# A change to a kernel

A Trainium2 kernel in raw Bass. Each change is traced through the code before it is run; then its result is given, and at the end why.

## The kernel

This version passes the check below. Parts that the changes do not touch are left out, as marked.

~~~python
from contextlib import ExitStack
import concourse.bass as bass
from concourse import mybir
F32 = mybir.dt.float32
F32R = mybir.dt.float32r
I32 = mybir.dt.int32
U32 = mybir.dt.uint32
U8 = mybir.dt.uint8
ACT = mybir.ActivationFunctionType
ALU = mybir.AluOpType
AX_X = mybir.AxisListType.X
P = 128
EPS = 1e-5
MASKED = -1000000000.0
NEG_HUGE = -3.0e38
def at(i, n=1):
    return bass.ds(i, n)
def wait(eng, sem, value):
    if isinstance(value, int) and value <= 0:
        return
    eng.wait_ge(sem, value)
def decoder_kernel(nc, io, dims):
    B, S, D, S2, DI, NST, TAPS, E, HF = dims
    KD = D // P
    KI = DI // P
    T = S // P
    G = B * T
    KC = -(-S2 // P)
    S2_LAST = S2 - (KC - 1) * P
    CH = -(-S2 // 4)
    CHUNKS = [(c * CH, min(S2, (c + 1) * CH)) for c in range(4)]
    KH = -(-HF // P)
    H_LAST = HF - (KH - 1) * P
    HH = HF // 2
    NT = (2 * B * S + E * (P - 1)) // P
    ffn_sorted = nc.dram_tensor("ffn_sorted", [NT * P, D], F32).ap()
    xn3_dram = nc.dram_tensor("xn3_dram", [G * P, D], F32).ap()
    b_dram = nc.dram_tensor("b_dram", [B, NST * S], F32).ap()
    top = ExitStack()
    with top:
        def sem(name):
            return top.enter_context(nc.semaphore(name))
        def buf(ctx, name, shape, dt=F32):
            return ctx.enter_context(nc.sbuf_tensor(name, shape, dt))
        x_all = buf(top, "x_all", [P, G, D])
        ident = buf(top, "ident", [P, P])
# ... lines 47 to 49 left out
STEADY = {
# ... lines 51 to 67 left out
FILL = {
# ... lines 69 to 74 left out
FIRST = {
# ... lines 76 to 82 left out
LAST = {
# ... lines 84 to 94 left out
DRAIN = {
# ... lines 96 to 106 left out
def mixer_phase(nc, io, dims, env, sem, buf):
    B, S, D, S2, DI, NST, TAPS, E, HF = dims
    KD, KI, T, KC = env["KD"], env["KI"], env["T"], env["KC"]
    S2_LAST, CHUNKS = env["S2_LAST"], env["CHUNKS"]
    x_all, ident, scores = env["x_all"], env["ident"], env["scores"]
    xn3_dram, b_dram, NT = (env[k] for k in ("xn3_dram", "b_dram", "NT"))
    STEPS = KI * NST
    NPT = -(-KC // 4)
    NAV = -(-KC // 2)
    NB = 4
    HS = 8
    DS = 2
    QCH = len(CHUNKS)
    with ExitStack() as ctx:
        def sb(name, shape, dt=F32):
            return buf(ctx, name, shape, dt)
        def ps(name):
            return ctx.enter_context(nc.psum_tensor(name, [P, 512], F32))
# ... lines 125 to 174 left out
        CONV_BANKS = (pm[1], pm[0], pm[1], pm[0])
        RES_BANKS = (pm[1], pm[0], pm[1], pm[0])
        DT_BANKS = (pm[1], pm[0], pm[0], pm[0])
        xn_m = sim[:, 1, 0:T * D].rearrange("p (t d) -> p t d", t=T)
        XN = (xn_m, xn, xn)
# ... lines 180 to 193 left out
        LN = [{k: sem(f"ln{i}_{k}") for k in ("stat", "mv", "var", "log", "r0", "newton", "xn", "tr", "xT")}
              for i in range(3)]
        XNT = (xnT_m, xnT_a, xnT_a)
        LN_BANKS = (pm, pa, pa)
        def rows(b, t):
            return x_all[:, b * T + t, :]
        def of_row(t, b, j):
            return t[:, (b % 2) * KI + j, :]
        def ln_statistics(dve, i, b):
            s, (stat, mv, var, log, r, tmp) = LN[i], ln_buf[i]
            for t in range(T):
                nc.vector.bn_stats(stat[:, t, :], rows(b, t)).then_inc(s["stat"], 1)
            dve.wait_ge(s["stat"], b * T + T)
            for t in range(T):
                nc.vector.bn_aggr(mv[:, t, :], stat[:, t, :]).then_inc(s["mv"], 1)
            dve.wait_ge(s["mv"], b * T + T)
            nc.vector.tensor_scalar(var[:], mv[:, :, 1], EPS, None, ALU.add).then_inc(s["var"], 1)
        def ln_root(act, i, b):
            s, (stat, mv, var, log, r, tmp) = LN[i], ln_buf[i]
            act.wait_ge(s["var"], b + 1)
            nc.scalar.activation(log[:], var[:], ACT.Ln).then_inc(s["log"], 1)
            act.wait_ge(s["log"], b + 1)
            nc.scalar.activation(r[:], log[:], ACT.Exp, scale=-0.5).then_inc(s["r0"], 1)
        def ln_normalise(dve, i, b):
# ... lines 218 to 227 left out
            for t in range(T):
                nc.vector.tensor_scalar(XN[i][:, t, :], rows(b, t), mv[:, t, 0:1], r[:, t:t + 1],
                                        ALU.subtract, ALU.mult).then_inc(s["xn"], 1)
        def ln_transpose(pe, i, b, k):
            for t in range(T):
                pe.wait_ge(LN[i]["xn"], b * T + t + 1)
                last = nc.tensor.transpose(LN_BANKS[i][k][:, t * P:(t + 1) * P], XN[i][:, t, k * P:(k + 1) * P], ident[:])
            last.then_inc(LN[i]["tr"], 1)
        def ln_evacuate(act, i, b):
            for k in range(KD):
                act.wait_ge(LN[i]["tr"], b * KD + k + 1)
                nc.scalar.copy(XNT[i][:, k, :], LN_BANKS[i][k][:]).then_inc(LN[i]["xT"], 1)
        with nc.Block() as block:
            @block.sync
            def _(sp):
# ... lines 243 to 258 left out
                sp.dma_start(env["ffn_sorted"].rearrange("(n p) d -> p n d", p=P),
                             zeros.unsqueeze(1).to_broadcast([P, NT, D])).then_inc(res_st, 16)
                def context(b):
                    wait(sp, av_mm, b * T)
                    wait(sp, s_mm, b * QCH * T)
                    wait(sp, ctx_ld, b * 48)
                    full = (KC - 1) * P
                    sp.dma_start(ctx_t[:], io["ctxT"][b].rearrange("(k p) s -> p k s", p=P)).then_inc(ctx_ld, 16)
                    sp.dma_start(ctx_n[:, 0:KC - 1, :], io["ctx"][b, 0:full, :].rearrange(
                        "(c p) d -> p c d", p=P)).then_inc(ctx_ld, 16)
                    sp.dma_start(ctx_n[0:S2_LAST, KC - 1, :], io["ctx"][b, full:S2, :]).then_inc(ctx_ld, 16)
                def load_mask(b, q):
                    wait(sp, pick_ok, b * QCH * T + QCH * (q - 1))
                    wait(sp, mask_ld, 16 * (b * T + q))
                    sp.dma_start(mask[:, q % 2, 0:S2], io["mask"][b, q * P:(q + 1) * P, :]).then_inc(mask_ld, 16)
                def store_b(b):
                    sp.wait_ge(b_ev, b + 1)
                    sp.dma_start(b_dram[b].rearrange("(n s) -> n s", n=NST), b_row).then_inc(b_st, 16)
                def load_b(b, c):
                    sp.wait_ge(b_st, 16 * (b + 1))
                    n = NST // NB
                    wait(sp, u_ok, b * STEPS - NST + n * (c + 1))
                    wait(sp, b_ld, 16 * (b * NB + c))
                    sp.dma_start(b_all[:, c * n:(c + 1) * n, :], b_dram[at(b), c * n * S:(c + 1) * n * S].to_broadcast(
                        (P, n * S)).rearrange("p (n s) -> p n s", n=n)).then_inc(b_ld, 16)
                def store_tokens(b):
                    for t in range(T):
                        sp.wait_ge(LN[2]["xn"], b * T + t + 1)
                        sp.dma_start(xn3_dram[at(b * S + t * P, P), :], xn[:, t, :]).then_inc(tok_st, 16)
                store_b(0)
                for c in range(NB):
# ... lines 290 to 316 left out
            def _(pool):
# ... lines 318 to 324 left out
                pool.dma_start(w_g[:], io["w_gT"].rearrange("(k p) e -> p k e", p=P)).then_inc(wa_ld, 16)
                nc.gpsimd.memset(ident[:], 0.0).then_inc(id_zero, 1)
                nc.gpsimd.memset(ones, 1.0).then_inc(ones_ok, 1)
                nc.gpsimd.memset(zeros, 0.0).then_inc(zero_ok, 1)
# ... lines 329 to 331 left out
                def times_x(b, j):
                    pool.wait_ge(dt_ok, b * KI + j + 1)
                    wait(pool, yg_ok, b * KI + j - 1)
                    nc.gpsimd.tensor_tensor(dtx[:, j % 2, :], dt_[:, j % 2, :], of_row(xs, b, j), ALU.mult).then_inc(dtx_ok, 1)
                def body(b, scan, inp, att_, when):
                    a, m = b - 1, b + 1
                    for i in range(STEPS):
                        j, n = divmod(i, NST)
                        if scan:
# ... lines 341 to 344 left out
                            if n == 0:
                                pool.wait_ge(dtx_ok, b * KI + j + 1)
                            wait(pool, scan_ok, b * STEPS + i - 1)
                            nc.gpsimd.tensor_tensor(u[:, i % 2, :], dtx[:, j % 2, :], b_all[:, n, :],
                                                    ALU.mult).then_inc(u_ok, 1)
# ... lines 350 to 378 left out
            def _(act):
                def exp_and_ln():
                    nc.scalar.preload_act_table_set("natural_log_exp_and_others")
                exp_and_ln()
                def softplus(b, j):
                    act.wait_ge(dt_mm, b * KI + j + 1)
                    wait(act, dt_ok, b * KI + j)
                    if j == 0:
                        act.wait_ge(b_st, 16 * (b + 1))
                    z, e, n = DT_BANKS[j], dt_[:, j % 2, :], 3 * (b * KI + j)
                    nc.scalar.activation(e, z[:], ACT.Abs, bias=b_dt[:, j:j + 1]).then_inc(sp_step, 1)
                    nc.scalar.activation(sp_pos[:], z[:], ACT.Relu, bias=b_dt[:, j:j + 1]).then_inc(pos_ok, 1)
                    act.wait_ge(sp_step, n + 1)
                    nc.scalar.activation(e, e, ACT.Exp, scale=-1.0).then_inc(sp_step, 1)
                    act.wait_ge(sp_step, n + 2)
                    nc.scalar.activation(e, e, ACT.Ln, bias=1.0).then_inc(sp_step, 1)
                def copy_sums(b, j):
                    act.wait_ge(sum_ok, b * STEPS + NST * (j + 1))
                    nc.scalar.copy(dtx[:, j % 2, :], ysum[:]).then_inc(yT_ok, 1)
                def silus(m):
                    act.wait_ge(conv_step, (TAPS - 1) * (m * KI + KI))
                    for j in range(KI):
                        nc.scalar.activation(of_row(xs, m, j), of_row(xs, m, j), ACT.Silu).then_inc(silu_ok, 1)
                    act.wait_ge(res_ev, m * KI + KI)
                    for j in range(KI):
                        nc.scalar.activation(of_row(gate, m, j), of_row(gate, m, j), ACT.Silu).then_inc(res_ok, 1)
                    exp_and_ln()
                def body(b, scan, inp, att_, when):
                    a, m = b - 1, b + 1
                    exp_and_ln()
                    for i in range(STEPS):
                        j, n = divmod(i, NST)
                        if scan:
                            if i == 0 and not att_:
                                act.wait_ge(a_ok, 1)
                            if n == 0:
                                act.wait_ge(dt_ok, b * KI + j + 1)
                            wait(act, scan_ok, b * STEPS + i - DS + 1)
                            nc.scalar.activation(da[i % DS][:], dt_[:, j % 2, :], ACT.Exp,
                                                 scale=a_neg[:, j, n:n + 1]).then_inc(da_ok, 1)
# ... lines 419 to 425 left out
                        if inp:
# ... lines 427 to 439 left out
                            for k in range(KI):
                                if i == when["res_copy"][k]:
                                    act.wait_ge(res_mm, m * KI + k + 1)
                                    if att_:
                                        act.wait_ge(yg_ok, a * KI + k + 1)
                                    nc.scalar.copy(of_row(gate, m, k), RES_BANKS[k][:]).then_inc(res_ev, 1)
                            if i == when["silu"]:
                                silus(m)
                            if i == when["b_copy"]:
                                act.wait_ge(b_mm, m + 1)
                                if scan:
                                    act.wait_ge(dt_ok, b * KI + KI)
                                nc.scalar.copy(b_row, pm[1][0:NST, :]).then_inc(b_ev, 1)
                            if not scan and i == when["a_exp"]:
                                act.wait_ge(w_ld, 16 * 6)
# ... lines 455 to 457 left out
                        if att_:
# ... lines 459 to 468 left out
                            for q in range(T):
# ... lines 470 to 485 left out
                                if i == when["av_copy"][q]:
                                    act.wait_ge(av_mm, a * T + q + 1)
                                    if q:
                                        act.wait_ge(o_mm, a * T + q)
                                    nc.scalar.copy(attT[:], pv[:, 0:D].rearrange("p (k m) -> p k m", k=KD)).then_inc(av_ok, 1)
                            if i == when["ln_f_root"]:
                                ln_root(act, 2, a)
# ... lines 493 to 501 left out
            def _(dve):
                def set_up_biases():
                    dve.wait_ge(ones_ok, 1)
                    dve.wait_ge(wa_ld, 16 * 9)
                    for k in range(KD):
                        nc.vector.tensor_scalar(bk_b[:, k, :], ones, b_qkv[:, 1, k:k + 1], None, ALU.mult).then_inc(bias_b, 1)
                        nc.vector.tensor_scalar(bv_b[:, k, :], ones, b_qkv[:, 2, k:k + 1], None, ALU.mult).then_inc(bias_b, 1)
# ... lines 509 to 521 left out
                def convolve(m, j):
                    x_ps, n = CONV_BANKS[j], (TAPS - 1) * (m * KI + j)
                    if isinstance(m, int) and m == 0:
                        dve.wait_ge(wi_ld, 48)
                    dve.wait_ge(tap_ok, m * KI + j + 1)
                    for s in range(1, TAPS):
                        if s > 1:
                            dve.wait_ge(conv_step, n + s - 1)
                        tail = of_row(xs, m, j)[:, s:S]
                        nc.vector.scalar_tensor_tensor(
                            out=tail, in0=x_ps[:, 0:S - s], scalar=w_conv[:, j, TAPS - 1 - s:TAPS - s],
                            in1=tail, op0=ALU.mult, op1=ALU.add).then_inc(conv_step, 1)
                def add_softplus(b, j):
                    dve.wait_ge(pos_ok, b * KI + j + 1)
                    dve.wait_ge(sp_step, 3 * (b * KI + j + 1))
                    nc.vector.tensor_tensor(dt_[:, j % 2, :], sp_pos[:], dt_[:, j % 2, :], ALU.add).then_inc(dt_ok, 1)
                def read_out(b, j):
                    dve.wait_ge(back_mm, b * KI + j + 1)
                    nc.vector.scalar_tensor_tensor(out=dtx[:, j % 2, :], in0=of_row(xs, b, j), scalar=d_skip[:, j:j + 1],
                                                   in1=ysum[:], op0=ALU.mult, op1=ALU.add).then_inc(y_ok, 1)
                    dve.wait_ge(y_ok, b * KI + j + 1)
                    if isinstance(b, int) and b == 0 and j == 0:
                        dve.wait_ge(res_st, 16)
                        dve.wait_ge(res_st, 16)
                    dve.wait_ge(res_ok, b * KI + j + 1)
                    nc.vector.tensor_tensor(yg[:, j, :], dtx[:, j % 2, :], of_row(gate, b, j), ALU.mult).then_inc(yg_ok, 1)
                def pick(a, q, c):
                    lo, hi = CHUNKS[c]
                    if c == 0:
                        dve.wait_ge(inv_ok, a * T + q + 1)
                    dve.wait_ge(s_mm, a * QCH * T + QCH * q + c + 1)
                    nc.vector.copy_predicated(sim[:, q % 2, lo:hi], mask[:, q % 2, lo:hi], pa[c % 2][:, 0:hi - lo]).then_inc(pick_ok, 1)
                def maximum(a, q):
                    dve.wait_ge(pick_ok, a * QCH * T + QCH * (q + 1))
                    nc.vector.reduce_max(row_max[:, q:q + 1], sim[:, q % 2, :], AX_X).then_inc(max_ok, 1)
                    dve.wait_ge(max_ok, a * T + q + 1)
                    nc.vector.tensor_scalar(row_max[:, q:q + 1], row_max[:, q:q + 1], -1.0, None,
                                            ALU.mult).then_inc(nmax_ok, 1)
                def body(b, scan, inp, att_, when):
                    a, m = b - 1, b + 1
                    for i in range(STEPS):
                        j, n = divmod(i, NST)
                        if scan:
                            dve.wait_ge(da_ok, b * STEPS + i + 1)
                            dve.wait_ge(u_ok, b * STEPS + i + 1)
                            wait(dve, sum_ok, b * STEPS + i - HS + 1)
                            nc.vector.tensor_tensor_scan(h[:, i % HS, :], da[i % DS][:], u[:, i % 2, :], 0.0,
                                                         ALU.mult, ALU.add).then_inc(scan_ok, 1)
# ... lines 570 to 602 left out
                        if att_:
# ... lines 604 to 606 left out
                            if i == when["ln_a_norm"]:
                                wait(dve, tok_st, 16 * T * a)
                                ln_normalise(dve, 1, a)
                            if i == when["row_const"]:
# ... lines 611 to 644 left out
            def _(pe):
                def set_up():
# ... lines 647 to 665 left out
                    last.then_inc(setup_mm, 1)
                def project_in(m, j, k, bank, done):
                    last = nc.tensor.matmul(bank[:], w_in[:, k, j * P:(j + 1) * P], xnT_m[:, k, :],
                                            start=k == 0, stop=k == KD - 1)
                    if k == KD - 1:
                        last.then_inc(done, 1)
                def project_dt(b, j, k):
                    last = nc.tensor.matmul(DT_BANKS[j][:], w_dt[:, k, j * P:(j + 1) * P], of_row(xs, b, k),
                                            start=k == 0, stop=k == KI - 1)
                    if k == KI - 1:
                        last.then_inc(dt_mm, 1)
                def sum_state(b, i):
                    if i % NST == 0:
                        wait(pe, y_ok, b * KI + i // NST)
                    pe.wait_ge(scan_ok, b * STEPS + i + 1)
                    n = i % NST
                    for t in range(T):
                        last = nc.tensor.matmul(ysum[:, t * P:(t + 1) * P], h[:, i % HS, t * P:(t + 1) * P], ident[:],
                                                is_transpose=True, start=n == 0 and t == 0, stop=n == NST - 1 and t == T - 1)
                    last.then_inc(sum_ok, 1)
                def turn_sums(b, j):
                    pe.wait_ge(yT_ok, b * KI + j + 1)
                    for t in range(T):
                        last = nc.tensor.transpose(ysum[:, t * P:(t + 1) * P], dtx[:, j % 2, t * P:(t + 1) * P], ident[:])
                    last.then_inc(back_mm, 1)
                def sum_states(b, i, scan, att_, when):
                    def summed(n):
                        return max(0, min(2 * (n - when["y_turn"] - 1), n))
# ... lines 694 to 778 left out
                def attention(a, i, scan, inp, when):
                    b = a + 1
                    for t in range(T):
                        if i == when["out_proj"][t]:
                            if t == 0:
                                pe.wait_ge(yg_ok, a * KI + KI)
                                wait(pe, LN[2]["xT"], a * KD)
                            for j in range(KI):
                                last = nc.tensor.matmul(pa[t // 2][:, t % 2 * D:t % 2 * D + D], yg[:, j, t * P:(t + 1) * P],
# ... lines 788 to 792 left out
                    if i == when["query_const"]:
                        pe.wait_ge(LN[1]["xT"], a * KD + KD)
                        wait(pe, r_ok, a)
                        for t in range(T):
                            for k in range(KD):
# ... lines 798 to 863 left out
                    for t in range(T):
                        if i == when["router"][t]:
                            if t == 0:
                                pe.wait_ge(LN[2]["xT"], a * KD + KD)
                            for k in range(KD):
                                last = nc.tensor.matmul(pv[:, t * E:(t + 1) * E], xnT_a[:, k, t * P:(t + 1) * P],
                                                        w_g[:, k, :], start=k == 0, stop=k == KD - 1)
                            if t == T - 1:
                                last.then_inc(r_mm, 1)
                def body(b, scan, inp, att_, when):
                    for i in range(STEPS):
                        if scan or att_ and i < NST:
                            sum_states(b, i, scan, att_, when)
                        if att_:
                            attention(b - 1, i, scan, inp, when)
                        if scan:
                            mamba_rest(b, i, inp, att_, when)
                        if inp:
                            mamba_in(b, i, scan, att_, when)
# ... lines 883 to 886 left out
                body(B - 1, True, False, True, LAST)
                body(B, False, False, True, DRAIN)
def routed_ffn_phase(nc, io, dims, env, sem, buf):
    B, S, D, S2, DI, NST, TAPS, E, HF = dims
    KD, G, KH, H_LAST, HH, NT = (env[k] for k in ("KD", "G", "KH", "H_LAST", "HH", "NT"))
    x_all, ident, scores = env["x_all"], env["ident"], env["scores"]
    ffn_sorted, xn3_dram = env["ffn_sorted"], env["xn3_dram"]
    NGU = KD * HF
    NW = 2 * NGU + KH * D
    PARTS = ((0, 2 * NGU), (2 * NGU, NW))
    COLS = NT + NT % 2
    LOOP = NT + 2
    with ExitStack() as ctx:
        def sb(name, shape, dt=F32):
            return buf(ctx, name, shape, dt)
        w_raw = sb("w_raw", [P, 2, NW])
        w_hi = sb("w_hi", [P, 2 * NW], F32R)
        w_lo = sb("w_lo", [P, 2 * NW], F32R)
        tok_in = sb("tok_in", [P, 2, D])
        tok = sb("tok", [P, NT, D])
        tokT_hi = sb("tokT_hi", [P, 2, KD * P], F32R)
        tokT_lo = sb("tokT_lo", [P, 2, KD * P], F32R)
        act_ = sb("act_", [P, HF])
        hid = sb("hid", [P, 2, HF])
        hidT_hi = sb("hidT_hi", [P, KH, P], F32R)
        hidT_lo = sb("hidT_lo", [P, KH, P], F32R)
        y_sb = sb("y_sb", [P, 2, D])
        tri = sb("tri", [P, P])
        ones = sb("ones2", [P, P])
        iot = sb("iot", [P, P], I32)
        iot_f = sb("iot_f", [P, P])
        num = sb("num", [P, G], I32)
        num_f = sb("num_f", [P, G])
        q_i = sb("q_i", [P, 2, G], I32)
        q_f = sb("q_f", [P, 2, G])
        r_f = sb("r_f", [P, 2, G])
# ... lines 923 to 948 left out
        y_two = tok[:, 0:G, :]
        place_row = w_lo[:, NW:NW + 2 * G * P].rearrange("p (k g m) -> p k g m", k=2, g=G)
        place_tile = w_lo[:, 0:2 * G * COLS].rearrange("p (k g t) -> p k g t", k=2, g=G)
        hot_tile = tok[:].rearrange("p i d -> p (i d)")[:, 0:2 * G * COLS].rearrange("p (k g t) -> p k g t", k=2, g=G)
        tile_end = sb("tile_end", [1, E + 4], I32)
        silu_scrap = sb("silu_scrap", [P, 1])
        pool_scrap2 = sb("pool_scrap2", [P, 16])
        def ps(name, n=512):
            return ctx.enter_context(nc.psum_tensor(name, [P, n], F32))
        ps_g = [ps("ps_g0"), ps("ps_g1")]
        ps_u = [ps("ps_u0"), ps("ps_u1")]
        ps_x, ps_h0, ps_h1, ps_y = ps("ps_x"), ps("ps_h0"), ps("ps_h1"), ps("ps_y")
        iota_ok, tri_zero, tri_ok, one_ok = (sem(n) for n in ("iota_ok", "tri_zero", "tri_ok", "one_ok"))
        step, mask_ok, rank_mm, pos_ok2, tab_ok = (sem(n) for n in ("step", "mask_ok", "rank_mm", "pos_ok2", "tab_ok"))
        tile_hot, row_hot, id_mm, id_ok = (sem(n) for n in ("tile_hot", "row_hot", "id_mm", "tok_id_ok"))
        out_st = sem("out_st")
        first_ld, wts_ld = ([sem(f"{n}{p}") for p in range(2)] for n in ("first_ld", "wts_ld"))
        w_pad, hi_ok, w_ok = sem("w_pad"), sem("hi_ok"), sem("w_ok")
        tile_ld, y_st = ([sem(f"{n}{p}") for p in range(2)] for n in ("tile_ld", "y_st"))
        PAIRS = 4
        tok_ld = [sem(f"tok_ld{n}") for n in range(PAIRS)]
        AHEAD = 4
        def so_far(i, p):
            return i * 8 + 16 - 8 * p
        x_mm, xT_hi, xT_lo, gu_mm, silu2_ok, hid_ok, h_mm, hT_hi, hT_lo, y_mm, y_ok2 = (
            sem(n) for n in ("x_mm", "xT_hi", "xT_lo", "gu_mm", "silu2_ok", "hid_ok", "h_mm", "hT_hi", "hT_lo", "y_mm",
                             "y_ok2"))
        low_ld, up_ld, comb = sem("low_ld"), [sem(f"up_ld{g}") for g in range(G // 2)], sem("comb")
        low_part, low_in, low_in2 = sem("low_part"), sem("low_in"), sem("low_in2")
        BY_POOL = G // 2
        def load_expert(eng, e, p, done):
            w, full, last = w_raw[:, p, :], (KH - 1) * P, NW - D
            for n, src in enumerate((io["w1T"], io["w2T"])):
                eng.dma_start(w[:, n * NGU:(n + 1) * NGU].rearrange("p (k h) -> p k h", k=KD),
                              src[at(e)].rearrange("a (k p) h -> p (a k) h", p=P)).then_inc(done, 16)
            eng.dma_start(w[:, 2 * NGU:last].rearrange("p (c d) -> p c d", d=D),
                          io["w3T"][at(e), 0:full, :].rearrange("a (c p) d -> p (a c) d", p=P)).then_inc(done, 16)
            eng.dma_start(w[0:H_LAST, last:NW], io["w3T"][at(e), full:HF, :].rearrange("a p d -> p (a d)")
                          ).then_inc(done, 16)
        def gathered(i):
            return 32 * (i // (2 * PAIRS) + 1) - (16 if i == NT - 1 and NT % 2 else 0)
        def reload(eng, e, p, done):
            eng.wait_ge(w_ok, 2 * e + 2)
            load_expert(eng, e + 2, p, done)
        with nc.Block() as block:
            @block.sync
            def _(sp):
                load_expert(sp, 0, 0, first_ld[0])
                load_expert(sp, 1, 1, first_ld[1])
                def load(i, q):
                    come = gathered(i) if isinstance(i, int) else (i - q) * (16 // PAIRS) + 32
                    sp.wait_ge(tok_ld[q // 2], come)
                    sp.dma_start(tok_in[:, q % 2, :], tok[:, at(i), :].rearrange("p a d -> p (a d)")
                                 ).then_inc(tile_ld[q % 2], 16)
                def store(i, p):
                    sp.wait_ge(y_ok2, i + 1)
                    sp.dma_start(ffn_sorted[at(i * P, P), :], y_sb[:, p, :]).then_inc(y_st[p], 16)
                for e in range(2):
                    reload(sp, e, e, first_ld[e])
                def store_and_load(i, q):
                    store(i, q % 2)
                    load(i + AHEAD, (q + AHEAD) % GROUP)
                GROUP = 2 * PAIRS
                LAST = (NT - AHEAD) // GROUP * GROUP
# ... lines 1013 to 1025 left out
            def _(pool):
# ... lines 1027 to 1036 left out
                def split(e, p):
                    for n, (lo, hi) in enumerate(PARTS):
                        nc.gpsimd.tensor_copy(w_hi[:, p * NW + lo:p * NW + hi], w_raw[:, p, lo:hi]).then_inc(hi_ok, 1)
                        pool.wait_ge(hi_ok, 2 * e + n + 1)
                        take_wait()
                        nc.gpsimd.tensor_tensor(w_lo[:, p * NW + lo:p * NW + hi], w_raw[:, p, lo:hi],
                                                w_hi[:, p * NW + lo:p * NW + hi].bitcast(F32), ALU.subtract).then_inc(w_ok, 1)
                taken = [0]
                def take_wait():
                    k = taken[0] % 16
                    nc.gpsimd.tensor_tensor(pool_scrap2[:, k:k + 1], ident[:, 0:1], ident[:, 0:1], ALU.mult)
                    taken[0] += 1
                def next_expert(e, p, loaded, count):
                    last_tile = pool.value_load(tile_end[0:1, at(e - 2)], min_val=1, max_val=NT)
                    pool.wait_ge(y_mm, last_tile)
                    take_wait()
                    pool.wait_ge(loaded, count)
                    take_wait()
                    split(e, p)
                pool.wait_ge(id_ok, 1)
                for i in range(NT):
                    if i % 2 == 0 and i >= 2 * PAIRS:
                        pool.wait_ge(tok_ld[i // 2 % PAIRS], gathered(i - 2 * PAIRS))
                    pool.indirect_dma_start(tok[:, i, :], None, xn3_dram,
                                            bass.IndirectOffsetOnAxis(ap=tok_id[:, i:i + 1], axis=0)
                                            ).then_inc(tok_ld[i // 2 % PAIRS], 16)
                pool.wait_ge(tab_ok, 1)
                for p in range(2):
                    next_expert(2 + p, p, first_ld[p], 128)
                    reload(pool, 2 + p, p, wts_ld[p])
                with pool.Fori(2, E // 2 - 1) as j:
                    for p in range(2):
                        next_expert(2 * j + p, p, wts_ld[p], 64 * (j - 1))
                        reload(pool, 2 * j + p, p, wts_ld[p])
                for p in range(2):
                    next_expert(E - 2 + p, p, wts_ld[p], 64 * (E // 2 - 2))
                def fetch(y, k, done):
                    for g in range(G):
                        pool.indirect_dma_start(y[:, g, :], None, ffn_sorted,
                                                bass.IndirectOffsetOnAxis(ap=pos[:, k, g:g + 1], axis=0)).then_inc(done(g), 16)
                def stored(n):
                    for p in range(2):
                        stores = pool.value_load(tile_end[0:1, E + 2 * p + n:E + 2 * p + n + 1], min_val=1, max_val=NT)
                        pool.wait_ge(y_st[p], stores * 16)
                        take_wait()
                pool.wait_ge(pos_ok2, 1)
                stored(0)
                fetch(y_one, 0, lambda g: low_ld)
# ... lines 1085 to 1091 left out
                fetch(y_two, 1, lambda g: up_ld[g // 2])
            @block.scalar
            def _(act):
                def round_tokens(i, p):
                    act.wait_ge(x_mm, i + 1)
                    wait(act, gu_mm, 2 * (i - 1))
                    nc.scalar.copy(tokT_hi[:, p, :], ps_x[:, 0:KD * P]).then_inc(xT_hi, 1)
                def silu(i):
                    for c in range(2):
                        act.wait_ge(gu_mm, 2 * i + c + 1)
                        wait(act, hid_ok, 2 * (i - 1) + c + 1)
                        nc.scalar.activation(act_[:, c * HH:(c + 1) * HH], ps_g[c][:, 0:HH], ACT.Silu).then_inc(silu2_ok, 1)
                def round_hidden(i):
                    act.wait_ge(h_mm, 2 * i + 2)
                    wait(act, y_mm, i)
                    nc.scalar.copy(hidT_hi[:, 0:4, :], ps_h0[:].rearrange("p (c m) -> p c m", c=4)).then_inc(hT_hi, 1)
                    nc.scalar.copy(hidT_hi[:, 4:KH - 1, :], ps_h1[:, 0:(KH - 5) * P].rearrange("p (c m) -> p c m", m=P)
                                   ).then_inc(hT_hi, 1)
                    nc.scalar.copy(hidT_hi[0:H_LAST, KH - 1, :], ps_h1[0:H_LAST, (KH - 5) * P:(KH - 4) * P]).then_inc(hT_hi, 1)
                act.wait_ge(w_pad, 1)
                for p in range(2):
                    act.wait_ge(first_ld[p], 64)
                    for lo, hi in PARTS:
                        nc.scalar.copy(w_hi[:, p * NW + lo:p * NW + hi], w_raw[:, p, lo:hi]).then_inc(hi_ok, 1)
                nc.scalar.activation(silu_scrap[:], ident[:, 0:1], ACT.Silu)
                round_tokens(0, 0)
                round_tokens(1, 1)
                silu(0)
                def pair(i):
                    for k in range(2):
                        round_hidden(i + k - 1)
                        round_tokens(i + k + 1, k)
                        silu(i + k)
                pair(1)
# ... lines 1126 to 1132 left out
                round_hidden(NT - 1)
            @block.vector
            def _(dve):
                count = [0]
                def chain(ins):
                    ins.then_inc(step, 1)
                    count[0] += 1
                    dve.wait_ge(step, count[0])
                def over_e(t):
                    return t.unsqueeze(2).to_broadcast([P, G, E])
                def over_g(t):
                    return t.unsqueeze(1).to_broadcast([P, G, E])
                nc.vector.memset(w_raw[H_LAST:P, :, NW - D:NW], 0.0).then_inc(w_pad, 1)
                dve.wait_ge(w_pad, 1)
                for part in (hidT_hi, hidT_lo):
                    nc.vector.tensor_copy(part[H_LAST:P, KH - 1, :], w_raw[H_LAST:P, 0, NW - D:NW - D + P]).then_inc(w_pad, 1)
                dve.wait_ge(iota_ok, 2)
                chain(nc.vector.tensor_copy(num_f[:], num[:]))
                chain(nc.vector.tensor_copy(iot_f[:], iot[:]))
                chain(nc.vector.tensor_copy(cnt_f[:], iot[:, 0:E]))
                chain(nc.vector.tensor_scalar(rev[:], cnt_f[:], -1.0, float(E), ALU.mult, ALU.add))
                chain(nc.vector.tensor_copy(tile_id[:], iot[0:1, 0:LOOP]))
                chain(nc.vector.tensor_copy(rest[:], scores[:]))
                for k in range(2):
                    chain(nc.vector.reduce_max(w_top[:, k, :], rest[:], AX_X))
                    chain(nc.vector.tensor_tensor(eq[:], rest[:], over_e(w_top[:, k, :]), ALU.is_equal))
                    chain(nc.vector.tensor_tensor(eq[:], eq[:], over_g(rev[:]), ALU.mult))
                    chain(nc.vector.reduce_max(km[:], eq[:], AX_X))
# ... lines 1161 to 1166 left out
                dve.wait_ge(one_ok, 3)
                chain(nc.vector.tensor_copy(tot[:], ps_u[0][:, 0:G * E].rearrange("p (g e) -> p e g", e=E)))
                flat = "p e g -> p (e g)"
                chain(nc.vector.tensor_tensor_scan(inc[:].rearrange(flat), seg[:].rearrange(flat), tot[:].rearrange(flat),
                                                   0.0, ALU.mult, ALU.add))
                chain(nc.vector.tensor_tensor(tot[:], inc[:], tot[:], ALU.subtract))
                chain(nc.vector.tensor_tensor(slot[:], ps_g[0][:, 0:G * E].rearrange("p (g e) -> p g e", e=E),
                                              tot[:].rearrange("p e g -> p g e"), ALU.add))
# ... lines 1175 to 1197 left out
                for k in range(2):
                    hot = [P, G, COLS]
                    chain(nc.vector.tensor_tensor(hot_tile[:, k], iot_f[:, 0:COLS].unsqueeze(1).to_broadcast(hot),
                                                  q_f[:, k, :].unsqueeze(2).to_broadcast(hot), ALU.is_equal))
                    nc.vector.tensor_tensor(place_tile[:, k, :, :], hot_tile[:, k],
                                            num_f[:].unsqueeze(2).to_broadcast(hot), ALU.mult).then_inc(tile_hot, 1)
                    for g in range(0, G, G // 2):
                        hot_r = [P, G // 2, P]
                        nc.vector.tensor_tensor(place_row[:, k, g:g + G // 2, :], iot_f[:].unsqueeze(1).to_broadcast(hot_r),
                                                r_f[:, k, g:g + G // 2].unsqueeze(2).to_broadcast(hot_r), ALU.is_equal
                                                ).then_inc(row_hot, 1)
                for k in range(2):
# ... lines 1210 to 1214 left out
                shape = [1, LOOP, E]
                chain(nc.vector.tensor_tensor(ge[:], tile_id[:].unsqueeze(2).to_broadcast(shape),
                                              tend[0:1, :].unsqueeze(1).to_broadcast(shape), ALU.is_ge))
                chain(nc.vector.reduce_sum(tile_e[:], ge[:], AX_X))
                chain(nc.vector.tensor_scalar(tile_e[:], tile_e[:], float(E - 1), None, ALU.min))
                chain(nc.vector.tensor_copy(tile_end[:, 0:E], tend[0:1, :]))
                chain(nc.vector.tensor_scalar(tile_end[:, E:E + 2], tend[0:1, E - 2:E], 1.0, None, ALU.add))
                chain(nc.vector.tensor_copy(tile_end[:, E + 2:E + 4], tend[0:1, E - 2:E]))
                chain(nc.vector.tensor_scalar(tile_end[:, E:E + 4], tile_end[:, E:E + 4], 1, None, ALU.arith_shift_right))
                nc.vector.tensor_copy(tile_expert[:], tile_e[:]).then_inc(tab_ok, 1)
                def multiply(i, p):
                    for c in range(2):
                        dve.wait_ge(silu2_ok, 2 * i + c + 1)
                        wait(dve, h_mm, 2 * (i - 1))
                        nc.vector.tensor_tensor(hid[:, p, c * HH:(c + 1) * HH], act_[:, c * HH:(c + 1) * HH],
                                                ps_u[c][:, 0:HH], ALU.mult).then_inc(hid_ok, 1)
                def rest_of_tokens(i, p):
                    dve.wait_ge(xT_hi, i + 1)
                    wait(dve, gu_mm, 2 * (i - 1))
                    nc.vector.tensor_tensor(tokT_lo[:, p, :], ps_x[:, 0:KD * P], tokT_hi[:, p, :].bitcast(F32),
                                            ALU.subtract).then_inc(xT_lo, 1)
                def rest_of_hidden(i):
                    for k, (c, n, rows_in, bank) in enumerate(((0, 4, P, ps_h0), (4, KH - 5, P, ps_h1), (KH - 1, 1, H_LAST, ps_h1))):
                        dve.wait_ge(hT_hi, 3 * i + (1 if k == 0 else 3))
                        wait(dve, y_mm, i)
                        col = c % 4 * P if k < 2 else (KH - 5) * P
                        nc.vector.tensor_tensor(hidT_lo[0:rows_in, c:c + n, :],
                                                bank[0:rows_in, col:col + n * P].rearrange("p (c m) -> p c m", m=P),
                                                hidT_hi[0:rows_in, c:c + n, :].bitcast(F32), ALU.subtract).then_inc(hT_lo, 1)
                def evacuate(i, p):
                    dve.wait_ge(y_mm, i + 1)
                    wait(dve, y_st[p], so_far(i - 2, p))
                    nc.vector.tensor_copy(y_sb[:, p, :], ps_y[:, 0:D]).then_inc(y_ok2, 1)
                def split_rest(e):
                    for n, (lo, hi) in enumerate(PARTS):
                        dve.wait_ge(hi_ok, 2 * e + n + 1)
                        nc.vector.tensor_tensor(w_lo[:, e * NW + lo:e * NW + hi], w_raw[:, e, lo:hi],
                                                w_hi[:, e * NW + lo:e * NW + hi].bitcast(F32), ALU.subtract).then_inc(w_ok, 1)
                split_rest(0)
                rest_of_tokens(0, 0)
                rest_of_tokens(1, 1)
                multiply(0, 0)
                split_rest(1)
                def pair(i):
                    for k in range(2):
                        rest_of_hidden(i + k - 1)
                        rest_of_tokens(i + k + 1, k)
                        multiply(i + k, 1 - k)
                        evacuate(i + k - 1, k)
# ... lines 1264 to 1288 left out
            def _(pe):
# ... lines 1290 to 1293 left out
                nc.tensor.matmul(ps_g[0][:, 0:G * E], tri[:], both[:].rearrange(flat), start=True, stop=True)
                nc.tensor.matmul(ps_u[0][:, 0:G * E], ones[:], both[:].rearrange(flat), start=True, stop=True).then_inc(rank_mm, 1)
                for k in range(2):
                    pe.wait_ge(tile_hot, k + 1)
# ... lines 1298 to 1304 left out
                def expert(i):
                    return pe.value_load(tile_expert[0:1, at(i)], min_val=0, max_val=E - 1)
                def transpose_tokens(i, p):
                    if isinstance(i, int) and i < AHEAD:
                        pe.wait_ge(tok_ld[i // 2 % PAIRS], gathered(i))
                        x = tok[:, i, :]
                    else:
                        pe.wait_ge(tile_ld[p], so_far(i - AHEAD, p))
                        x = tok_in[:, p, :]
                    wait(pe, xT_lo, i)
                    for k in range(KD):
                        last = nc.tensor.transpose(ps_x[:, k * P:(k + 1) * P], x[:, k * P:(k + 1) * P], ident[:])
                    last.then_inc(x_mm, 1)
                def gate_up(i, p):
                    e = expert(i)
                    pe.wait_ge(w_ok, 2 * e + 1)
                    pe.wait_ge(xT_lo, i + 1)
                    parts = ((tokT_hi, w_hi), (tokT_hi, w_lo), (tokT_lo, w_hi))
                    for c in range(2):
                        wait(pe, hid_ok, 2 * (i - 1) + c + 1)
                        for out, first in ((ps_g[c], c * HH), (ps_u[c], NGU + c * HH)):
                            for k in range(KD):
                                for n, (x, w) in enumerate(parts):
                                    last = nc.tensor.matmul(out[:, 0:HH], x[:, p, k * P:(k + 1) * P],
                                                            w[:, at(e % 2 * NW + (first + k * HF), HH)],
                                                            start=k == 0 and n == 0, stop=k == KD - 1 and n == 2)
                        last.then_inc(gu_mm, 1)
                def transpose_hidden(i, p):
                    pe.wait_ge(hid_ok, 2 * i + 2)
                    wait(pe, hT_lo, 3 * i)
                    for c in range(4):
                        last = nc.tensor.transpose(ps_h0[:, c * P:(c + 1) * P], hid[:, p, c * P:(c + 1) * P], ident[:])
                    last.then_inc(h_mm, 1)
                    for c in range(4, KH):
                        n = P if c < KH - 1 else H_LAST
                        last = nc.tensor.transpose(ps_h1[0:n, (c - 4) * P:(c - 3) * P], hid[:, p, c * P:c * P + n], ident[:])
                    last.then_inc(h_mm, 1)
                def down(i):
                    e = expert(i)
                    pe.wait_ge(w_ok, 2 * e + 2)
                    wait(pe, y_ok2, i)
                    pe.wait_ge(hT_lo, 3 * i + 3)
                    parts = ((hidT_hi, w_hi), (hidT_hi, w_lo), (hidT_lo, w_hi))
                    for c in range(KH):
                        for n, (x, w) in enumerate(parts):
                            last = nc.tensor.matmul(ps_y[:, 0:D], x[:, c, :],
                                                    w[:, at(e % 2 * NW + (2 * NGU + c * D), D)],
                                                    start=c == 0 and n == 0, stop=c == KH - 1 and n == 2)
                    last.then_inc(y_mm, 1)
                pe.wait_ge(w_pad, 3)
                transpose_tokens(0, 0)
                transpose_tokens(1, 1)
                gate_up(0, 0)
                def pair(i):
                    for k in range(2):
                        transpose_hidden(i + k - 1, k)
                        transpose_tokens(i + k + 1, k)
                        gate_up(i + k, 1 - k)
                        down(i + k - 1)
                pair(1)
                with pe.Fori(3, NT - 2, 2) as i:
                    pair(i)
# ... lines 1367 to 1375 left out
def kernel(x, ctx_1024, mask_BxSxS2_bk1, L0_attn_W_in, L0_attn_W_conv, L0_attn_b_conv, L0_attn_W_x, L0_attn_W_dt,
# ... lines 1377 to 1381 left out
    def lay(a, *axes):
        a = np.asarray(a)
        return np.ascontiguousarray(a.transpose(axes) if axes else a)
    def columns(a):
        return lay(np.asarray(a).reshape(-1, P), 1, 0)
    B, S, D = x.shape
    S2 = ctx_1024.shape[1]
    DI, NST = L0_attn_A_log.shape
    TAPS = L0_attn_W_conv.shape[2]
    E, HF, _ = L0_ffn_W1.shape
# ... lines 1392 to 1414 left out
    io = {k: nc.dram_tensor(f"in_{k}", a.shape, mybir.dt.from_np(a.dtype), kind="ExternalInput").ap()
          for k, a in arrays.items()}
    io["out"] = nc.dram_tensor("out", [B * S, D], F32, kind="ExternalOutput").ap()
# ... lines 1418 to 1421 left out
~~~

## The check

Each version is built for the chip and then run in the instruction-level simulator with its race detector on. The run must end, and the outputs must be finite and agree with the reference within bounds. A version can fail by a data race, a semaphore race, a deadlock, NaN or inf, wrong values, a read of memory that it has not written, or a refusal by the build. The simulator fills memory that was never written with NaN and refuses most reads of bytes that still belong to an earlier tile.

## Change 1, to the kernel above

~~~diff
--- before.py
+++ after.py
@@ -896,6 +896,7 @@
     PARTS = ((0, 2 * NGU), (2 * NGU, NW))
     COLS = NT + NT % 2
     LOOP = NT + 2
+    WLD = 16 * 5
     with ExitStack() as ctx:
         def sb(name, shape, dt=F32):
             return buf(ctx, name, shape, dt)
@@ -963,7 +964,7 @@
         tile_hot, row_hot, id_mm, id_ok = (sem(n) for n in ("tile_hot", "row_hot", "id_mm", "tok_id_ok"))
         out_st = sem("out_st")
         first_ld, wts_ld = ([sem(f"{n}{p}") for p in range(2)] for n in ("first_ld", "wts_ld"))
-        w_pad, hi_ok, w_ok = sem("w_pad"), sem("hi_ok"), sem("w_ok")
+        hi_ok, w_ok = sem("hi_ok"), sem("w_ok")
         tile_ld, y_st = ([sem(f"{n}{p}") for p in range(2)] for n in ("tile_ld", "y_st"))
         PAIRS = 4
         tok_ld = [sem(f"tok_ld{n}") for n in range(PAIRS)]
@@ -983,8 +984,9 @@
                               src[at(e)].rearrange("a (k p) h -> p (a k) h", p=P)).then_inc(done, 16)
             eng.dma_start(w[:, 2 * NGU:last].rearrange("p (c d) -> p c d", d=D),
                           io["w3T"][at(e), 0:full, :].rearrange("a (c p) d -> p (a c) d", p=P)).then_inc(done, 16)
-            eng.dma_start(w[0:H_LAST, last:NW], io["w3T"][at(e), full:HF, :].rearrange("a p d -> p (a d)")
-                          ).then_inc(done, 16)
+            for half in range(2):
+                eng.dma_start(w[half * H_LAST:(half + 1) * H_LAST, last:NW],
+                              io["w3T"][at(e), full:HF, :].rearrange("a p d -> p (a d)")).then_inc(done, 16)
         def gathered(i):
             return 32 * (i // (2 * PAIRS) + 1) - (16 if i == NT - 1 and NT % 2 else 0)
         def reload(eng, e, p, done):
@@ -1062,14 +1064,14 @@
                                             ).then_inc(tok_ld[i // 2 % PAIRS], 16)
                 pool.wait_ge(tab_ok, 1)
                 for p in range(2):
-                    next_expert(2 + p, p, first_ld[p], 128)
+                    next_expert(2 + p, p, first_ld[p], 2 * WLD)
                     reload(pool, 2 + p, p, wts_ld[p])
                 with pool.Fori(2, E // 2 - 1) as j:
                     for p in range(2):
-                        next_expert(2 * j + p, p, wts_ld[p], 64 * (j - 1))
+                        next_expert(2 * j + p, p, wts_ld[p], WLD * (j - 1))
                         reload(pool, 2 * j + p, p, wts_ld[p])
                 for p in range(2):
-                    next_expert(E - 2 + p, p, wts_ld[p], 64 * (E // 2 - 2))
+                    next_expert(E - 2 + p, p, wts_ld[p], WLD * (E // 2 - 2))
                 def fetch(y, k, done):
                     for g in range(G):
                         pool.indirect_dma_start(y[:, g, :], None, ffn_sorted,
@@ -1105,12 +1107,10 @@
                     act.wait_ge(h_mm, 2 * i + 2)
                     wait(act, y_mm, i)
                     nc.scalar.copy(hidT_hi[:, 0:4, :], ps_h0[:].rearrange("p (c m) -> p c m", c=4)).then_inc(hT_hi, 1)
-                    nc.scalar.copy(hidT_hi[:, 4:KH - 1, :], ps_h1[:, 0:(KH - 5) * P].rearrange("p (c m) -> p c m", m=P)
+                    nc.scalar.copy(hidT_hi[:, 4:KH, :], ps_h1[:, 0:(KH - 4) * P].rearrange("p (c m) -> p c m", m=P)
                                    ).then_inc(hT_hi, 1)
-                    nc.scalar.copy(hidT_hi[0:H_LAST, KH - 1, :], ps_h1[0:H_LAST, (KH - 5) * P:(KH - 4) * P]).then_inc(hT_hi, 1)
-                act.wait_ge(w_pad, 1)
                 for p in range(2):
-                    act.wait_ge(first_ld[p], 64)
+                    act.wait_ge(first_ld[p], WLD)
                     for lo, hi in PARTS:
                         nc.scalar.copy(w_hi[:, p * NW + lo:p * NW + hi], w_raw[:, p, lo:hi]).then_inc(hi_ok, 1)
                 nc.scalar.activation(silu_scrap[:], ident[:, 0:1], ACT.Silu)
@@ -1142,10 +1142,6 @@
                     return t.unsqueeze(2).to_broadcast([P, G, E])
                 def over_g(t):
                     return t.unsqueeze(1).to_broadcast([P, G, E])
-                nc.vector.memset(w_raw[H_LAST:P, :, NW - D:NW], 0.0).then_inc(w_pad, 1)
-                dve.wait_ge(w_pad, 1)
-                for part in (hidT_hi, hidT_lo):
-                    nc.vector.tensor_copy(part[H_LAST:P, KH - 1, :], w_raw[H_LAST:P, 0, NW - D:NW - D + P]).then_inc(w_pad, 1)
                 dve.wait_ge(iota_ok, 2)
                 chain(nc.vector.tensor_copy(num_f[:], num[:]))
                 chain(nc.vector.tensor_copy(iot_f[:], iot[:]))
@@ -1234,13 +1230,16 @@
                     nc.vector.tensor_tensor(tokT_lo[:, p, :], ps_x[:, 0:KD * P], tokT_hi[:, p, :].bitcast(F32),
                                             ALU.subtract).then_inc(xT_lo, 1)
                 def rest_of_hidden(i):
-                    for k, (c, n, rows_in, bank) in enumerate(((0, 4, P, ps_h0), (4, KH - 5, P, ps_h1), (KH - 1, 1, H_LAST, ps_h1))):
-                        dve.wait_ge(hT_hi, 3 * i + (1 if k == 0 else 3))
-                        wait(dve, y_mm, i)
-                        col = c % 4 * P if k < 2 else (KH - 5) * P
-                        nc.vector.tensor_tensor(hidT_lo[0:rows_in, c:c + n, :],
-                                                bank[0:rows_in, col:col + n * P].rearrange("p (c m) -> p c m", m=P),
-                                                hidT_hi[0:rows_in, c:c + n, :].bitcast(F32), ALU.subtract).then_inc(hT_lo, 1)
+                    wait(dve, y_mm, i)
+                    dve.wait_ge(hT_hi, 2 * i + 1)
+                    for c, n, bank in ((0, 4, ps_h0), (4, KH - 5, ps_h1)):
+                        if c:
+                            dve.wait_ge(hT_hi, 2 * i + 2)
+                        nc.vector.tensor_tensor(hidT_lo[:, c:c + n, :], bank[:, 0:n * P].rearrange("p (c m) -> p c m", m=P),
+                                                hidT_hi[:, c:c + n, :].bitcast(F32), ALU.subtract).then_inc(hT_lo, 1)
+                    low_half = hidT_hi[H_LAST:P, KH - 1, :]
+                    nc.vector.tensor_tensor(low_half, ps_h1[H_LAST:P, (KH - 5) * P:(KH - 4) * P], low_half.bitcast(F32),
+                                            ALU.subtract).then_inc(hT_lo, 1)
                 def evacuate(i, p):
                     dve.wait_ge(y_mm, i + 1)
                     wait(dve, y_st[p], so_far(i - 2, p))
@@ -1336,8 +1335,9 @@
                         last = nc.tensor.transpose(ps_h0[:, c * P:(c + 1) * P], hid[:, p, c * P:(c + 1) * P], ident[:])
                     last.then_inc(h_mm, 1)
                     for c in range(4, KH):
-                        n = P if c < KH - 1 else H_LAST
-                        last = nc.tensor.transpose(ps_h1[0:n, (c - 4) * P:(c - 3) * P], hid[:, p, c * P:c * P + n], ident[:])
+                        block = hid[:, p, c * P:(c + 1) * P] if c < KH - 1 else (
+                            hid[:, p, c * P:HF].unsqueeze(1).to_broadcast([P, 2, H_LAST]))
+                        last = nc.tensor.transpose(ps_h1[:, (c - 4) * P:(c - 3) * P], block, ident[:])
                     last.then_inc(h_mm, 1)
                 def down(i):
                     e = expert(i)
@@ -1346,12 +1346,11 @@
                     pe.wait_ge(hT_lo, 3 * i + 3)
                     parts = ((hidT_hi, w_hi), (hidT_hi, w_lo), (hidT_lo, w_hi))
                     for c in range(KH):
-                        for n, (x, w) in enumerate(parts):
+                        for n, (x, w) in enumerate(parts if c < KH - 1 else parts[0:2]):
                             last = nc.tensor.matmul(ps_y[:, 0:D], x[:, c, :],
                                                     w[:, at(e % 2 * NW + (2 * NGU + c * D), D)],
-                                                    start=c == 0 and n == 0, stop=c == KH - 1 and n == 2)
+                                                    start=c == 0 and n == 0, stop=c == KH - 1 and n == 1)
                     last.then_inc(y_mm, 1)
-                pe.wait_ge(w_pad, 3)
                 transpose_tokens(0, 0)
                 transpose_tokens(1, 1)
                 gate_up(0, 0)
~~~

### Trace

1. Hunks in diff order.
   - `WLD = 16 * 5` is a new constant for the weight-load count.
   - Semaphore `w_pad` disappears.
   - `load_expert` gains a fifth DMA. The tail of `w3T` now goes to partitions `0:H_LAST` and `H_LAST:2*H_LAST` of `w_raw[:, p, last:NW]`.
   - Pool counts 128, 64*(j-1) and 64*(E//2-2) become multiples of `WLD`.
   - ACT `round_hidden` goes from three copies to two, the second covering `hidT_hi[:, 4:KH, :]` from `ps_h1`. The `w_pad` wait goes, and `first_ld` is awaited at `WLD`.
   - DVE loses the memset and the two pad copies.
   - DVE `rest_of_hidden` uses `hT_hi` at two per tile, writes `hidT_lo` chunks 0..KH-2, and rewrites `hidT_hi[H_LAST:P, KH-1, :]` in place.
   - PE transposes the last block from a doubled view of `hid` into all rows of `ps_h1`.
   - PE `down` runs two products for the last chunk. Its `w_pad` wait goes.

2. Does the shape arithmetic hold? The scheme needs 2*H_LAST = P. The value of HF is in unprinted inputs. The old code started DVE operands at partition `H_LAST` and held chunks 4..KH-1 in the one bank `ps_h1`. HF = 704 fits: KH = 6, H_LAST = 64, HH = 352. The numbers below use it, with D = 256 as the `pa[t // 2]` packing suggests. NGU = 1408 and NW = 2816 + 1536 = 4352. The value 64 is an inference from the code's form, so some doubt stays with it.

3. Weight load. The fourth and fifth DMAs write rows 0:64 and 64:128 of columns 4096:4352 in slot p, both from `full:HF`, which is 64 rows by 256 after the rearrange. The destination shape is [64, 256] in both cases. The two destinations are disjoint. Every row of the tail is now written, so the removed memset leaves no unwritten bytes there. Chunks 0..4 come from the third DMA over all 128 rows.

4. Load counts. `load_expert(sp, 0, 0, first_ld[0])` brings 5*16 = 80, and ACT waits for 80. SP `reload` adds 80 more, giving 160 = 2*WLD, which Pool awaits for expert 2+p. The later increments are issued only after `w_ok` reaches 2e+2. DVE raises that after `hi_ok`, which ACT raises after its own wait for 80, so early completions of the reload cannot satisfy that wait.
   Pool's first reload into `wts_ld[p]` loads expert 4+p and gives 80; at j = 2 the wait is WLD*1 = 80. At a j = 3 it would be 160, after the reload made in the j = 2 trip. The final wait, WLD*(E//2-2), equals one load before the loop plus E//2-3 in it. Each wait asks for the full sum of everything issued, so a mixed partial count cannot pass it.

5. Reuse of `w_raw`. Is the new bottom half overwritten while still being read? Both `split` and `split_rest` read all partitions of `w_raw[:, p, lo:hi]`, and `reload` waits for both `w_ok` increments of that expert. The ACT read comes before `hi_ok`, which DVE waits on. The second half is therefore under the same chain as the first.

6. Removed waits. ACT's `w_pad` wait ordered the memset before its `w_hi` copy; the memset is gone. DVE's own wait ordered the memset before the pad copies, also gone. PE's `w_pad` 3 covered the memset and two pads. Did it protect something else? DVE raised it before its table work, so it never ordered the `ps_*` banks. `transpose_tokens(0, 0)` still waits `tok_ld[0]`, itself behind Pool's `id_ok`. `gate_up(0, 0)` waits `w_ok` 1, raised after DVE's table reads of `ps_g[0]` and `ps_u[0]`. Left-out lines of the phase could name `w_pad`, but they are said to be untouched and no guess is made.

7. Pad of `hidT_lo`. Chunk 5 of `hidT_lo` is no longer written by anything. Is it read? For c = 5, `parts[0:2]` is (hidT_hi, w_hi) and (hidT_hi, w_lo), so `hidT_lo` is read only for c < 5. DVE writes 0:4, and with c = 4, n = KH-5 = 1, chunk 4. All read chunks are covered.

8. The transposed block. `hid[:, p, 640:704]` is [128, 64]; unsqueezed and broadcast it is [128, 2, 64] with step 0 in the middle dim. Dim 0 still steps one row, so the partition rule is kept; a later step of zero stays inside the row. The data is the stationary operand, as `sum_state` shows with `h` before `ident`. It has 128 columns, so the output is 128 rows by 128 columns at `ps_h1[:, 128:256]`, ending 1 KiB into the 2 KiB bank. Rows m and 64+m both receive hidden column 640+m. In fp32, the 2-byte pairing of narrow transposes does not arise. Whether the builder's transpose takes a three-dimensional input with a repeat is something the Trainium skill does not say; the instruction format has step/count pairs for it.

9. ACT side. Copy one reads `ps_h0`; copy two reads 2*128 columns of `ps_h1` into `hidT_hi[:, 4:6, :]`, all rows, after `h_mm` 2i+2. `hT_hi` becomes 2i+2. Tile 0: 1, 2. Tile 1: 3, 4. Tile NT-1 ends at 2NT. DVE waits 2i+1 and then 2i+2, which match.

10. Could the DVE reads of `ps_h0` collide with ACT? ACT finishes its `ps_h0` copy before count 2i+1, and DVE touches `ps_h1` only after 2i+2, so each bank has one reader at a time. PE rewrites them for tile i+1 only after `hT_lo` 3(i+1), which implies both ACT copies through DVE's waits. That rules out the PSUM conflict.

11. In-place subtraction. `low_half` is `hidT_hi[64:128, 5, :]`. Inputs are `ps_h1[64:128, 128:256]` and its own bytes seen as F32: one PSUM and one SBUF input, both starting at partition 64 with 64 rows. At most one PSUM tensor input is allowed and only one is used. The same-engine predecessor wrote `hidT_lo` and read chunk 4, so no fresh DVE result is consumed without a wait. ACT's write is ordered by `hT_hi` 2i+2. Input and output patterns coincide element for element, and a two-source instruction does not use the split-port mode. The output keeps the F32R dtype.

12. `hT_lo` counts: two in the loop plus one gives 3 per tile. `down(i)` waits 3i+3, reached only after the in-place write. ACT overwrites `hidT_hi` for tile i+1 after `y_mm` i+1, hence after `down(i)` has read it. For i = 0 the `y_mm` wait is skipped with nothing earlier to protect. At a middle tile i = 5, DVE waits `y_mm` 5, 11 and 12 on `hT_hi`, and raises `hT_lo` to 18, exactly what PE needs. DVE's earlier `y_mm` wait asks for `down(i-1)`, which PE issues before needing tile i's `hT_lo`, so no cycle forms.

13. Values. Chunk 5 stationary is [hi; lo] and the weights are [W; W] in both `w_hi` and `w_lo`. The two products give hi*Whi + lo*Whi and hi*Wlo + lo*Wlo. That is the old three terms plus a tiny extra one, which moves toward the exact product. Start falls on c = 0, n = 0 and stop on c = 5, n = 1, the last matmul issued; `y_mm` rides on it.

14. Weighing. No count, order or coverage fault was found. The riskiest new access is the in-place rewrite of `hidT_hi`. It is closed by `dve.wait_ge(hT_hi, 2 * i + 2)` before it and `pe.wait_ge(hT_lo, 3 * i + 3)` after it. Remaining risk is a build refusal of the repeated stationary view, or an H_LAST other than 64. The forecast is that the version passes.

Verdict before the run: it passes the check (chance of passing: 84 in 100).

### Result

The version was refused by the build.

~~~text
AssertionError: matmul: the stationary operand (lhsT) lowers to [[1408, 128], [0, 2], [1, 64]], which must be a [K, M] pattern with exactly one free dimension (got 3 dims including the partition dim); slice or rearrange lhsT so its free dims merge (the compiler back end: "RHS AP can only have one free dimension")
  line 1287, in routed_ffn_phase: @block.tensor
  line 1363, in _: pair(1)
  line 1359, in pair: transpose_hidden(i + k - 1, k)
  line 1340, in transpose_hidden: last = nc.tensor.transpose(ps_h1[:, (c - 4) * P:(c - 3) * P], block, ident[:])
~~~

## Trying a fix

The build refuses `transpose_hidden`: the stationary operand lowers to [[1408, 128], [0, 2], [1, 64]], while only one free dimension is allowed. The row step 1408 is 2 * HF of `hid`, so HF = 704, KH = 6 and H_LAST = 64. The two later dims come from `unsqueeze(1).to_broadcast([P, 2, H_LAST])`, which change 1 put into `block`. A step of 0 followed by 64 unit steps cannot merge into one dim. Step 8 left this question open. A repair that leaves the ACT and DVE reads alone must still put hidden columns 640 to 703 into both halves of `ps_h1`. Two transposes of the plain 64-column slice, one to rows 0:64 and one to rows 64:128, do so without widening `hid` or adding a vector write and its counts. No other printed transpose or matmul repeats its stationary operand.

~~~diff
--- before.py
+++ after.py
@@ -1336,7 +1336,7 @@
                     last.then_inc(h_mm, 1)
                     for c in range(4, KH):
-                        block = hid[:, p, c * P:(c + 1) * P] if c < KH - 1 else (
-                            hid[:, p, c * P:HF].unsqueeze(1).to_broadcast([P, 2, H_LAST]))
-                        last = nc.tensor.transpose(ps_h1[:, (c - 4) * P:(c - 3) * P], block, ident[:])
+                        n = P if c < KH - 1 else H_LAST
+                        for r in range(0, P, n):
+                            last = nc.tensor.transpose(ps_h1[r:r + n, (c - 4) * P:(c - 3) * P], hid[:, p, c * P:c * P + n], ident[:])
                     last.then_inc(h_mm, 1)
                 def down(i):
~~~

Each stationary slice now has one free dimension of 128 or 64 columns. Both halves of the last block are written on disjoint partitions before the unchanged second `h_mm` increment, so every count stays. The new risk is the output that starts at partition 64, which needs column tile 64 and may be refused or handled differently. A smaller risk is a fault in the in-place `low_half` rewrite that the build stop hid. A pass is likely. Chance of passing: 83 in 100.

The patched version was refused by the build.

~~~text
DOES NOT COMPILE: (Matmult: I-8487)Source Kernel "kernel:"File "kernel.py",line 1340 [INTERNAL_ERROR] [NCC_IBIR151] PSUM partition on transpose matrix multiplication outputs must be 0, got partition 64 instead!
[cut]
~~~

### A second try, on top of the first

The first fault is gone: the one-dimensional slices were accepted. The patch fell short at another rule, which the refused view had hidden. The compiler wants this transpose output at PSUM partition 0 and got 64; the rest of the message is cut. At line 1340 the loop `for r in range(0, P, n)` reaches r = 64 for the last block, so `ps_h1[64:128, 128:256]` starts at partition 64. A repair can fill those rows from an output starting at 0. The window `hid[:, p, HF - P:HF]` holds columns 576 to 703, so its transpose puts 640 to 703 in rows 64:128 and 576 to 639 in rows 0:64. A second transpose of `hid[:, p, 640:704]`, issued after it, overwrites rows 0:64 with 640 to 703. This leaves the ACT and DVE reads and all counts alone.

~~~diff
--- before.py
+++ after.py
@@ -1337,6 +1337,7 @@
                     for c in range(4, KH):
                         n = P if c < KH - 1 else H_LAST
-                        for r in range(0, P, n):
-                            last = nc.tensor.transpose(ps_h1[r:r + n, (c - 4) * P:(c - 3) * P], hid[:, p, c * P:c * P + n], ident[:])
+                        if n < P:
+                            nc.tensor.transpose(ps_h1[:, (c - 4) * P:(c - 3) * P], hid[:, p, HF - P:HF], ident[:])
+                        last = nc.tensor.transpose(ps_h1[0:n, (c - 4) * P:(c - 3) * P], hid[:, p, c * P:c * P + n], ident[:])
                     last.then_inc(h_mm, 1)
                 def down(i):
~~~

Both outputs start at partition 0, with 128 and 64 stationary columns, forms the passing kernel already used. TensorE completes matmuls in program order, so rows 0:64 end with the narrow result, and the second `h_mm` increment rides on that last write. The window is complete at `hid_ok` 2i+2. The risk left is the race detector on two unguarded writes to rows 0:64, and a later fault in the `low_half` rewrite. A pass is likely. Chance of passing: 85 in 100.

The patched version passed the check.

The run confirms that the wide transpose followed by the narrow one builds, raises no race and gives values within bounds; the patched version was not run on a chip. The patch cures the fault for the check and keeps every part of the change: the doubled block, the two products and the removed pads. It gives up only one repeated view for one more transpose per tile. No other printed place needs mending. The second try says that the refused view had hidden the rule on the output partition. It had not: the output of change 1, `ps_h1[:, (c - 4) * P:(c - 3) * P]`, started at partition 0, and the first patch brought that fault in.

## Why change 1 failed

The first rule comes from the build's message: a stationary operand is a [K, M] pattern with exactly one free dimension. Before the change, `hid[:, p, c * P:c * P + n]` kept it. The second rule comes from the compiler: a float32 transpose output, as in this kernel, starts at PSUM partition 0. Before the change, `ps_h1[0:n, (c - 4) * P:(c - 3) * P]` kept that one. Change 1 kept it too, and only the first patch broke it, so change 1 failed by the first rule alone.

On a chip. The build refuses this version, so no program exists and nothing reaches a chip.

The trace in hindsight. Step 8 went wrong. It identified the block as the stationary operand and wrote its shape as [128, 2, 64] with step 0. It then leaned on the claim that "the instruction format has step/count pairs for it". A general operand layout does not show that a stationary operand may use every pair. Step 14 kept the repeat as a small leftover risk; the question was left open and yet weighed as nearly closed.

The printed code gave a cue: the other stationary operands in view, such as `h[:, i % HS, t * P:(t + 1) * P]` and `x[:, c, :]`, each keep one contiguous free dim. That made the doubled view the only one of its kind, though it did not state the rule.

Step 2's HF = 704 was an inference, and the message confirms it. The semaphore counts of steps 4, 9 and 12 hold, and the patched version passed with them unchanged.

To carry over. When a change passes a broadcast or rearranged view as the stationary operand of a matmul or transpose, write out its [step, count] pairs and check that the free dims merge into one; a repeat with step 0 beside a column dim does not merge. When a change or a repair adds or moves the output of a float32 transpose, check also that it starts at PSUM partition 0.
